# A change to a kernel

A Trainium2 kernel in raw Bass. Each change is traced through the code before it is run; then its result is given, and at the end why.

## The inputs

From the reference program:

~~~python
kernel_name = 'mk_xattn_ffn_d2_seqx_r8_6976c0'
~~~

The reference program's inputs, by name, type and shape:

~~~text
x: float32 [32, 128, 128]
ctx_1024: float32 [32, 120, 128]
mask_Bx1xSxS2_ik0: int32 [32, 1, 128, 120]
L0_xattn_Wq: float32 [128, 128]
L0_xattn_Wk: float32 [128, 128]
L0_xattn_Wv: float32 [128, 128]
L0_xattn_gru_wih: float32 [384, 128]
L0_xattn_gru_whh: float32 [384, 128]
L0_xattn_gru_bih: float32 [384]
L0_xattn_gru_bhh: float32 [384]
L0_xattn_slot_norm_w: float32 [128]
L0_xattn_input_norm_w: float32 [128]
L0_ffn_W_router: float32 [8, 128]
L0_ffn_b_router: float32 [8]
L0_ffn_experts_inter: float32 [8, 128, 512]
L0_ffn_experts_out: float32 [8, 512, 128]
L1_xattn_W_Q: float32 [128, 128]
L1_xattn_W_K: float32 [128, 128]
L1_xattn_W_V: float32 [128, 128]
L1_xattn_W_O: float32 [128, 128]
L1_ffn_Wr: float32 [128, 8]
L1_ffn_br: float32 [8]
L1_ffn_W1: float32 [8, 128, 512]
L1_ffn_b1: float32 [8, 512]
L1_ffn_W2: float32 [8, 512, 128]
L1_ffn_b2: float32 [8, 128]
~~~

## The kernel

This version passes the check below. Parts that the changes do not touch are left out, as marked.

~~~python
from contextlib import ExitStack
import concourse.bass as bass
from concourse import mybir
F32 = mybir.dt.float32
BF16 = mybir.dt.bfloat16
I32 = mybir.dt.int32
ALU = mybir.AluOpType
ACT = mybir.ActivationFunctionType
AX = mybir.AxisListType.X
B, S, D = 32, 128, 128
M = 120
G = 4
SLOTS = 2
NG = B // G // SLOTS
ITERS = 3
E, HID = 8, 512
# ... lines 17 to 19 left out
ROWS = E * CAP0
CT = CAP0 // 128
H, DK = 16, 8
HG = 4
BIG = 1.0e30
EPS_LN, EPS_RMS = 1e-5, 1e-6
STOP = 9
def build(nc, t, out):
    ctx = ExitStack()
    with ctx:
        def sb(name, shape, dt=F32, of=ctx):
            return of.enter_context(nc.sbuf_tensor(name, shape, dt))
        def sem(name):
            return ctx.enter_context(nc.semaphore(name))
        def sems(names):
            return {n: sem("s_" + n) for n in names.split()}
        rows_d = [nc.dram_tensor(f"rows{l}", [ROWS, D], F32, kind="Internal").ap() for l in range(2)]
        res_d = [nc.dram_tensor(f"res{l}", [ROWS, D], F32, kind="Internal").ap() for l in range(2)]
        bank = [ctx.enter_context(nc.psum_tensor(f"bank{i}", [128, 512], F32)) for i in range(8)]
        bank4 = None
        ident = sb("ident", [128, 128])
        ident_bf = sb("ident_bf", [128, 128], BF16)
# ... lines 42 to 48 stand in the diff
        eps_ln = sb("eps_ln", [128, G])
        eps_rms = sb("eps_rms", [128, G])
# ... lines 51 to 54 left out
        wT = sb("wT", [128, 11, D])
        mT = sb("mT", [128, D])
        wr = [sb(f"wr{l}", [128, E]) for l in range(2)]
        br = [sb(f"br{l}", [128, E]) for l in range(2)]
# ... lines 59 to 62 left out
        gbi = sb("gbi", [128, 3])
        gbh = sb("gbh", [128, 3])
# ... lines 65 to 71 stand in the diff
        def per(name, shape, dt=F32, of=ctx):
            return [sb(f"{name}{s}", shape, dt, of) for s in range(SLOTS)]
# ... lines 74 to 81 left out
        g1 = sb("g1", [128, B])
        eight = sb("eight", [128, B, E])
        chain = sb("chain", [128, E, B])
        base = [sb(f"base{l}", [128, E, B]) for l in range(2)]
# ... lines 86 to 89 left out
        w1 = per("w1", [128, HID])
        w2 = per("w2", [128, HC, D])
        hT = per("hT", [128, HC, CAP0])
        va = per("va", [M, H, DK + 1])
# ... lines 94 to 96 left out
        cT = per("cT", [128, G, M], of=early)
# ... lines 98 to 100 left out
        st = per("st", [128, G * 6], of=early)
        mv = per("mv", [128, G, 2], of=early)
        pw = per("pw", [128, G], of=early)
# ... lines 104 to 106 left out
        mx = per("mx", [M, G], of=early)
# ... lines 108 to 115 left out
        ex = per("ex", [M, G, S], of=early)
# ... lines 117 to 121 left out
        uu = per("uu", [128, G * S], of=early)
        early.close()
# ... lines 124 to 133 stand in the diff
        rsa = per("rsa", [128, 1])
        ha = per("ha", [128, D])
        haT = per("haT", [128, S])
# ... lines 137 to 150 stand in the diff
        setup_ev = sem("setup_ev")
        setup_m = sem("setup_m")
        setup_done = sem("setup_done")
# ... lines 154 to 171 stand in the diff
        c_v = t["ctx_1024"].rearrange("(g b) m d -> g m b d", b=G)
        out_v = out.rearrange("b s d -> s b d")
        base_v = [r.rearrange("(p r) d -> p (r d)", p=128) for r in rows_d]
        res_v = [r.rearrange("(e c p) d -> e p c d", e=E, p=128) for r in res_d]
# ... lines 176 to 188 stand in the diff
                at = (W_V, W_QQ, W_KK, W_VV, W_OO)[k]
                sp.dma_start(raw[:, at, :], t[name]).then_inc(w_in, 16)
# ... lines 191 to 195 left out
            sp.dma_start(wr[1][:, :], t["L1_ffn_Wr"]).then_inc(w_in, 16)
# ... lines 197 to 214 left out
            def experts_sp(l):
# ... lines 216 to 231 left out
                with sp.Fori(1, E // SLOTS) as i:
# ... lines 233 to 236 left out
                for s in range(SLOTS):
                    store(E // SLOTS - 1, s)
# ... lines 239 to 259 stand in the diff
            pool.memset(ones_bf[:, :], 1.0).then_inc(k_pool, 1)
            pool.memset(minus_half[:, :], -0.5).then_inc(k_pool, 1)
            pool.memset(eps_ln[:, :], EPS_LN).then_inc(k_pool, 1)
            pool.memset(eps_rms[:, :], EPS_RMS).then_inc(k_pool, 1)
            pool.memset(ones_row[:, :], 1.0).then_inc(k_pool, 1)
            for s in range(SLOTS):
                pool.memset(v_s[s][:, :, D:D + 1], 1.0).then_inc(k_pool, 1)
            pool.wait_ge(k_pool, 8)
            pool.affine_select(out=ident[:, :], in_=ident[:, :], compare_op=ALU.not_equal, fill=1.0,
                               base=0, pattern=[[-1, 128]], channel_multiplier=1).then_inc(k_pool, 1)
            pool.affine_select(out=before[:, :], in_=ones_bf[:, :], compare_op=ALU.is_gt, fill=0.0,
                               base=0, pattern=[[1, 128]], channel_multiplier=-1).then_inc(k_pool, 1)
# ... lines 272 to 275 left out
            pool.iota(base_i[:, :, :], pattern=[[CAP0, E], [CAP1, B]], base=0, channel_multiplier=0).then_inc(k_pool, 1)
            pool.wait_ge(k_pool, 13)
            pool.tensor_copy(base[1][:, :, :], base_i[:, :, :]).then_inc(k_pool, 1)
            pool.memset(chain[:, :, :], 1.0).then_inc(k_pool, 1)
            pool.wait_ge(k_pool, 15)
            pool.memset(chain[:, :, 0:1], 0.0).then_inc(k_pool, 1)
            for e in range(E):
# ... lines 283 to 294 stand in the diff
                pool.tensor_tensor(mid[0:rows, :], src, eps[0:rows, :], ALU.add).then_inc(A[s_mid], 1)
                pool.wait_ge(A[s_mid], n)
                pool.tensor_tensor(dst[0:rows, :], mid[0:rows, :], minus_half[0:rows, :], ALU.pow).then_inc(A[s_dst], 1)
            with pool.Fori(0, NG) as i:
# ... lines 299 to 330 left out
            def dispatch(l):
                f = F
                pool.wait_ge(f["slot"], l + 1)
                if l:
                    pool.wait_ge(C["keep"], B)
                else:
                    pool.wait_ge(A["f_keep"], B // G)
                pool.wait_ge(zeroed, 16 * 2 * (ROWS // 128 // CT))
                for b in range(B):
                    for k in range(2):
# ... lines 341 to 373 stand in the diff
            act.wait_ge(setup_T, 1)
            for j in range(4):
                act.activation(wT[:, j, :], bank[0][:, j * D:(j + 1) * D], ACT.Identity,
                               **({"scale": win[:, 0:1]} if j == 0 else {}))
# ... lines 378 to 438 left out
            def experts_act(l):
# ... lines 440 to 442 left out
                with act.Fori(0, E // SLOTS) as i:
                    for s in range(SLOTS):
# ... lines 445 to 447 left out
                        act.activation(xeT[s][:, 512:CAP0], bank[1][:, 0:D], ACT.Identity).then_inc(f["Tev"], 1)
                        for c in range(HC):
                            act.wait_ge(f["h"], n * HC - (HC - 1 - c))
                            bias = {"bias": b1T[:, bass.ds((i * SLOTS + s) * HC + c, 1)]} if l else {}
                            act.activation(hT[s][:, c, CAP0 // 2:CAP0], bank[3 + 2 * (c % 2)][:, 0:CAP0 // 2],
                                           ACT.Relu, **bias).then_inc(f["hevA"], 1)
                        act.wait_ge(f["y"], n)
# ... lines 455 to 504 stand in the diff
            pe.wait_ge(w_in, 16 * NWD)
            pe.wait_ge(k_pool, K_POOL)
            for j in range(11):
                pe.transpose(bank[j // 4][:, (j % 4) * D:(j % 4 + 1) * D], raw[:, j, :], ident[:, :])
            pe.transpose(bank[3][:, 0:E], small[:, :], ident[0:E, 0:E])
            pe.transpose(bank[3][:, 32:64], b1raw[:, :], ident[0:32, 0:32])
            pe.matmul(bank[3][:, 128:256], wqk[:, 1, :], wqk[:, 0, :], start=True, stop=True).then_inc(setup_T, 1)
            pe.wait_ge(setup_ev, 1)
            with pe.Fori(0, NG) as i:
                for s in range(SLOTS):
                    n = occ1(i, s)
                    b0, b1, b2, b3 = bank[4 * s:4 * s + 4]
# ... lines 517 to 520 left out
                for s in range(SLOTS):
                    n = occ1(i, s)
                    b0, b1, b2, b3 = bank[4 * s:4 * s + 4]
# ... lines 524 to 533 left out
                for it in range(ITERS):
                    for s in range(SLOTS):
                        n = occ(i, it, s)
                        b0, b1, b2, b3 = bank[4 * s:4 * s + 4]
# ... lines 538 to 608 left out
            def experts_pe(l):
# ... lines 610 to 615 left out
                with pe.Fori(0, E // SLOTS) as i:
                    for s in range(SLOTS):
# ... lines 618 to 633 left out
                        pe.wait_ge(f["hevA"], n * HC)
                        for r in range(CT):
                            o = bank[6 + r // 4][:, (r % 4) * D:(r % 4 + 1) * D]
                            if l:
                                pe.matmul(o, ones_row[:, :], b2r[:, bass.ds((i * SLOTS + s) * D, D)], start=True, stop=False)
                            for c in range(HC):
                                last = pe.matmul(o, hT[s][:, c, r * 128:(r + 1) * 128], w2[s][:, c, :],
# ... lines 641 to 737 stand in the diff
            dve.wait_ge(w_in, 16 * NWD)
            dve.tensor_tensor(gb2[:, :], gbi[:, 0:2], gbh[:, 0:2], ALU.add).then_inc(setup_m, 1)
            dve.wait_ge(setup_m, 1)
            dve.tensor_scalar(gb2[:, :], gb2[:, :], 0.5, None, ALU.mult).then_inc(setup_m, 1)
            dve.tensor_scalar(wslot[:, :], wslot[:, :], float(D) ** -0.5, None, ALU.mult).then_inc(setup_m, 1)
            dve.wait_ge(setup_m, 3)
            dve.wait_ge(k_pool, K_POOL)
            dve.tensor_reduce(band[:, :], ident[:, :].rearrange("p (c j d) -> p j c d", j=HG, d=DK), AX.XY, ALU.add).then_inc(setup_m, 1)
            def ln(src, s, n, st_n, mv_n, rr_n, ln_n):
# ... lines 747 to 849 left out
                def step(ins):
                    steps[0] += 1
                    ins.then_inc(f["dd"], 1)
                    dve.wait_ge(f["dd"], steps[0])
# ... lines 854 to 879 left out
                dve.tensor_copy(gx[:, :], g1[:, :]).then_inc(f["pos"], 1)
# ... lines 881 to 891 left out
                dve.tensor_scalar(gv[:, :, :], gp[:, :, :], cap, float(2 * ROWS), ALU.is_ge, ALU.mult).then_inc(f["tot"], 1)
# ... lines 893 to 905 left out
                dve.tensor_copy(g1[:, :], gx[:, :]).then_inc(f["slot"], 1)
            def experts_dve(l):
                f = F
                with dve.Fori(0, E // SLOTS) as i:
                    for s in range(SLOTS):
                        n = occ1(i, s) + l * E
                        for c in range(HC):
                            dve.wait_ge(f["h"], n * HC - (HC - 1 - c))
                            if l:
                                last = dve.tensor_scalar(hT[s][:, c, 0:CAP0 // 2], bank[2 + 2 * (c % 2)][:, 0:CAP0 // 2],
                                                         b1T[:, bass.ds((i * SLOTS + s) * HC + c, 1)], 0.0, ALU.add, ALU.max)
                            else:
                                last = dve.tensor_scalar(hT[s][:, c, 0:CAP0 // 2], bank[2 + 2 * (c % 2)][:, 0:CAP0 // 2],
                                                         0.0, None, ALU.max)
                            last.then_inc(f["hevD"], 1)
# ... lines 921 to 1014 stand in the diff
        'L0_ffn_experts_out', 'L1_xattn_W_Q', 'L1_xattn_W_K', 'L1_xattn_W_V', 'L1_xattn_W_O', 'L1_ffn_Wr',
# ... lines 1016 to 1031 left out
~~~

## The check

Each version is built for the chip and then run in the instruction-level simulator with its race detector on. The run must end, and the outputs must be finite and agree with the reference within bounds. A version can fail by a data race, a semaphore race, a deadlock, NaN or inf, wrong values, a read of memory that it has not written, or a refusal by the build. The simulator fills memory that was never written with NaN and refuses most reads of bytes that still belong to an earlier tile.

## Change 1, to the kernel above

~~~diff
--- before.py
+++ after.py
@@ -42,7 +42,6 @@
         ones_bf = sb("ones_bf", [128, 128], BF16)
         before = sb("before", [128, 128], BF16)
         ones_row = sb("ones_row", [1, 128])
-        head_sel = sb("head_sel", [48, H, M], BF16)
         band = sb("band", [128, HG])
         iota_e = sb("iota_e", [128, E])
         minus_half = sb("minus_half", [128, G])
@@ -65,7 +64,9 @@
         gb2 = sb("gb2", [128, 2])
         xs = sb("xs", [128, B, D])
         hs = sb("hs", [128, B, D])
-        yk = sb("yk", [128, B * 2, D])
+        ye = sb("ye", [128, E * CT, D])
+        yg = [sb(f"yg{s}", [128, 2, D]) for s in range(SLOTS)]
+        pick = [sb(f"pick{s}", [128, 2], I32) for s in range(SLOTS)]
         lg = sb("lg", [128, B, E])
         gate = sb("gate", [128, 2, B])
         slot_i = sb("slot_i", [128, 2, B], I32)
@@ -124,10 +125,8 @@
         ca = per("ca", [M, D])
         mk = per("mk", [128, M], I32)
         mb = per("mb", [128, M], BF16)
-        mbT = per("mbT", [M, S], BF16)
         caT = per("caT", [128, M])
         kb = per("kb", [128, HG, M])
-        xa = per("xa", [128, D])
         sta = per("sta", [128, 6])
         mva = per("mva", [128, 2])
         pwa = per("pwa", [128, 1])
@@ -137,14 +136,18 @@
         qT = per("qT", [128, S])
         mxa = per("mxa", [128, H])
         nm = per("nm", [128, H])
-        nr = per("nr", [128, H])
-        nmp = per("nmp", [128, 3, H], BF16)
-        nmT = per("nmT", [3 * H, S], BF16)
+        pr = per("pr", [128, H, M])
         pT = per("pT", [M, H * S])
         den = per("den", [128, H])
         rden = per("rden", [128, H])
         oa = per("oa", [128, D])
         oT = per("oT", [128, S])
+        stb = per("stb", [128, 6])
+        mvb = per("mvb", [128, 2])
+        pwb = per("pwb", [128, 1])
+        rsb = per("rsb", [128, 1])
+        hb = per("hb", [128, D])
+        hbT = per("hbT", [128, S])
         w_in = sem("w_in")
         k_pool = sem("k_pool")
         setup_T = sem("setup_T")
@@ -154,18 +157,18 @@
         zeroed = sem("zeroed")
         stored = sem("stored")
         F = {k: sem(f"f_{k}") for k in
-             ("d dd ex pos posr tot slot scat w0 w1 in0 in1 T Tev h hevD hevA y yevD yevA out gath").split()}
+             ("d dd ex pos posr tot slot scat w0 w1 in0 in1 T Tev h hevD hevA y yevD yevA out").split()}
         route_steps = [0]
         C = {k: sem("c_" + k) for k in
-             ("in0 in1 x1 x2 st mv pw rr ln T Tev q qev cT cTev k kev v vev mb mbT mbTev s mx nm hi r1 mid lo "
-              "nT nTev p ex pv den rd o oT oTev w x3 st2 mv2 pw2 rr2 ln2 keep T2 T2ev lg lgev").split()}
+             ("in0 in1 g0 g1 pick x1 x2 st mv pw rr ln T Tev kqv kqev vev mb s mx nm sub ex pt pev pv den rd o "
+              "oT oTev w x3 st2 mv2 pw2 rr2 ln2 keep T2 T2ev lg lgev").split()}
         Z = {k: sem("z_" + k) for k in "a b".split()}
         A = sems("ctx_in0 x_in0 ctx_in1 x_in1 ctx_ms ctx_rr ctx_T ctx_Tev ctx_G ctx_Gev ctx_V ctx_Vev "
                  "x_st x_mv x_rr x_ln x_T x_Tev "
                  "i_tok i_ms i_pw i_rr i_sn i_snT i_snTev i_sc i_mx i_nb i_ex i_rm i_vr i_u i_cs i_ci i_ut "
                  "i_uT i_uTev i_hn i_r i_z i_xn i_tr i_tz i_r2 i_q i_q2 i_n i_z2 i_d i_v i_s "
                  "f_T f_x f_st f_mv f_pw f_rr f_ln f_T2 f_T2ev f_lg f_lgev f_keep x_pw ctx_pw")
-        K_POOL = 31
+        K_POOL = 29
         block = ctx.enter_context(nc.Block())
         W_V, W_IH, W_HH, W_QQ, W_KK, W_VV, W_OO = 0, 1, 4, 7, 8, 9, 10
         x_v = t["x"].rearrange("(g b) s d -> g s b d", b=G)
@@ -176,13 +179,25 @@
         rows_v = [r.rearrange("(e c p) d -> e p c d", e=E, p=128) for r in rows_d]
         w1_v = (t["L0_ffn_experts_inter"], t["L1_ffn_W1"])
         w2_v = [w.rearrange("e (c p) d -> e p c d", p=128) for w in (t["L0_ffn_experts_out"], t["L1_ffn_W2"])]
-        ye = yk[:, 0:E * CT, :]
         mask_v = t["mask_Bx1xSxS2_ik0"].rearrange("b a s m -> (b a) s m")
         NWD = 19
         def occ(i, it, s, per_turn=ITERS):
             return i * (per_turn * SLOTS) + it * SLOTS + s + 1
         def occ1(i, s):
             return i * SLOTS + s + 1
+        FIRST, LAST = -3, B + 2
+        def batch_of(i, s, k):
+            return i * SLOTS + s + k, (s + k) % SLOTS, i + (s + k) // SLOTS
+        def inside(b):
+            return not isinstance(b, int) or 0 <= b < B
+        def pipeline(eng, step):
+            for b in range(FIRST, 2 * SLOTS):
+                step(b // SLOTS, b % SLOTS)
+            with eng.Fori(2, (B - 3) // SLOTS) as i:
+                for s in range(SLOTS):
+                    step(i, s)
+            for b in range((B - 3) // SLOTS * SLOTS, LAST + 1):
+                step(b // SLOTS, b % SLOTS)
         @block.sync
         def _(sp):
             for k, name in enumerate(("L0_xattn_Wv", "L1_xattn_W_Q", "L1_xattn_W_K", "L1_xattn_W_V", "L1_xattn_W_O")):
@@ -239,21 +254,24 @@
             sp.wait_ge(Z["a"], 1)
             for l in range(2):
                 for j in range(ROWS // 128 // CT):
-                    sp.dma_start(base_v[l][:, j * CT * D:(j + 1) * CT * D], yk[:, 0:CT, :].rearrange("p c d -> p (c d)")).then_inc(zeroed, 16)
+                    sp.dma_start(base_v[l][:, j * CT * D:(j + 1) * CT * D], ye[:, 0:CT, :].rearrange("p c d -> p (c d)")).then_inc(zeroed, 16)
             experts_sp(0)
             for s in range(SLOTS):
                 sp.dma_start(ca[s][:, :], t["ctx_1024"][s]).then_inc(C[f"in{s}"], 16)
                 sp.dma_start(mk[s][:, :], mask_v[s]).then_inc(C[f"in{s}"], 16)
-            with sp.Fori(1, B // SLOTS) as i:
-                for s in range(SLOTS):
-                    sp.wait_ge(C["cT"], occ1(i - 1, s))
-                    sp.wait_ge(C["mb"], occ1(i - 1, s))
-                    sp.dma_start(ca[s][:, :], t["ctx_1024"][bass.ds(i * SLOTS + s, 1)].rearrange("a m d -> m (a d)")).then_inc(C[f"in{s}"], 16)
-                    sp.dma_start(mk[s][:, :], mask_v[bass.ds(i * SLOTS + s, 1)].rearrange("a q m -> q (a m)")).then_inc(C[f"in{s}"], 16)
+            def step(i, s):
+                b, v, turn = batch_of(i, s, 3)
+                if inside(b) and (not isinstance(b, int) or b >= SLOTS):
+                    sp.wait_ge(C["T"], b - 1)
+                    sp.wait_ge(C["mb"], b - 1)
+                    sp.dma_start(ca[v][:, :], t["ctx_1024"][bass.ds(b, 1)].rearrange("a m d -> m (a d)")).then_inc(C[f"in{v}"], 16)
+                    sp.dma_start(mk[v][:, :], mask_v[bass.ds(b, 1)].rearrange("a q m -> q (a m)")).then_inc(C[f"in{v}"], 16)
+            pipeline(sp, step)
             experts_sp(1)
-            sp.wait_ge(Z["b"], B // G)
-            sp.dma_start(out_v, xs[:, :, :]).then_inc(stored, 16)
-            sp.wait_ge(stored, 16)
+            with sp.Fori(0, B // G) as i:
+                sp.wait_ge(Z["b"], (i + 1) * G)
+                sp.dma_start(out_v[:, bass.ds(i * G, G), :], xs[:, bass.ds(i * G, G), :]).then_inc(stored, 16)
+            sp.wait_ge(stored, 16 * (B // G))
         @block.gpsimd
         def _(pool):
             pool.memset(ident[:, :], 0.0).then_inc(k_pool, 1)
@@ -283,12 +301,9 @@
                 pool.memset(eight[:, :, e:e + 1], float(E - e)).then_inc(k_pool, 1)
             for s in range(SLOTS):
                 pool.memset(va[s][:, :, DK:DK + 1], 1.0).then_inc(k_pool, 1)
-            pool.memset(head_sel[:, :, :], 0.0).then_inc(k_pool, 1)
-            for a in range(3):
-                pool.wait_ge(k_pool, 27 + a)
-                pool.affine_select(out=head_sel[:, :, :], in_=head_sel[:, :, :], compare_op=ALU.not_equal, fill=1.0,
-                                   base=-H * a, pattern=[[-1, H], [0, M]], channel_multiplier=1).then_inc(k_pool, 1)
-            pool.memset(yk[:, :, :], 0.0).then_inc(Z["a"], 1)
+            for s in range(SLOTS):
+                pool.memset(yg[s][:, :, :], 0.0).then_inc(k_pool, 1)
+            pool.memset(ye[:, :, :], 0.0).then_inc(Z["a"], 1)
             pool.tensor_copy(ident_bf[:, :], ident[:, :]).then_inc(k_pool, 1)
             def power(src, dst, rows, n, s_src, s_mid, mid, s_dst, eps):
                 pool.wait_ge(A[s_src], n)
@@ -341,33 +356,48 @@
                         pool.indirect_dma_start(out=rows_d[l], out_offset=bass.IndirectOffsetOnAxis(ap=slot_i[:, k, b:b + 1], axis=0),
                                                 in_=hs[:, b, :], in_offset=None, bounds_check=ROWS - 1,
                                                 oob_is_err=False).then_inc(f["scat"], 16)
-            def collect(l):
-                f = F
-                pool.wait_ge(f["out"], 16 * E * (l + 1))
-                for b in range(B):
-                    for k in range(2):
-                        pool.indirect_dma_start(out=yk[:, 2 * b + k, :], out_offset=None, in_=res_d[l],
-                                                in_offset=bass.IndirectOffsetOnAxis(ap=slot_i[:, k, b:b + 1], axis=0),
-                                                bounds_check=ROWS - 1, oob_is_err=False).then_inc(f["gath"], 16)
-            def power1(s, n, s_src, s_mid, s_dst):
+            def fetch(l, b, v):
+                pool.tensor_copy(pick[v][:, :].unsqueeze(2), slot_i[:, :, bass.ds(b, 1)]).then_inc(C["pick"], 1)
+                pool.to_reg(l * B + b + 1)
+                pool.wait_ge(k_pool, K_POOL)
+                pool.wait_ge(C["pick"], l * B + b + 1)
+                for k in range(2):
+                    pool.indirect_dma_start(out=yg[v][:, k, :], out_offset=None, in_=res_d[l],
+                                            in_offset=bass.IndirectOffsetOnAxis(ap=pick[v][:, k:k + 1], axis=0),
+                                            bounds_check=ROWS - 1, oob_is_err=False).then_inc(C[f"g{v}"], 16)
+            def power1(n, src, mid, dst, s_src, s_mid, s_dst):
                 pool.wait_ge(C[s_src], n)
-                pool.tensor_tensor(pwa[s][:, :], mva[s][:, 1:2], eps_ln[:, 0:1], ALU.add).then_inc(C[s_mid], 1)
+                pool.tensor_tensor(mid[:, :], src[:, 1:2], eps_ln[:, 0:1], ALU.add).then_inc(C[s_mid], 1)
                 pool.wait_ge(C[s_mid], n)
-                pool.tensor_tensor(rsa[s][:, :], pwa[s][:, :], minus_half[:, 0:1], ALU.pow).then_inc(C[s_dst], 1)
+                pool.tensor_tensor(dst[:, :], mid[:, :], minus_half[:, 0:1], ALU.pow).then_inc(C[s_dst], 1)
+            def step(i, s):
+                b, v, turn = batch_of(i, s, 3)
+                if inside(b):
+                    pool.to_reg(b)
+                    if not isinstance(b, int) or b >= SLOTS:
+                        pool.wait_ge(C["x2"], b - 1)
+                        pool.wait_ge(C[f"g{v}"], 32 * turn)
+                    fetch(0, b, v)
+                b, v, turn = batch_of(i, s, 2)
+                if inside(b):
+                    power1(b + 1, mva[v], pwa[v], rsa[v], "mv", "pw", "rr")
+                b, v, turn = batch_of(i, s, -2)
+                if inside(b):
+                    power1(b + 1, mvb[v], pwb[v], rsb[v], "mv2", "pw2", "rr2")
+                    pool.wait_ge(C["ln2"], b + 1)
+                    pool.tensor_copy(hs[:, bass.ds(b, 1), :], hb[v][:, :].unsqueeze(1)).then_inc(C["keep"], 1)
             dispatch(0)
-            collect(0)
-            with pool.Fori(0, B // SLOTS) as i:
-                for s in range(SLOTS):
-                    power1(s, occ1(i, s), "mv", "pw", "rr")
-                for s in range(SLOTS):
-                    power1(s, occ1(i, s), "mv2", "pw2", "rr2")
-                for s in range(SLOTS):
-                    n = occ1(i, s)
-                    pool.wait_ge(C["ln2"], n)
-                    pool.tensor_copy(xs[:, bass.ds(i * SLOTS + s, 1), :], xa[s][:, :].unsqueeze(1))
-                    pool.tensor_copy(hs[:, bass.ds(i * SLOTS + s, 1), :], ha[s][:, :].unsqueeze(1)).then_inc(C["keep"], 1)
+            pool.wait_ge(F["out"], 16 * E)
+            pipeline(pool, step)
             dispatch(1)
-            collect(1)
+            pool.wait_ge(F["out"], 16 * E * 2)
+            for s in range(SLOTS):
+                fetch(1, s, s)
+            with pool.Fori(1, B // SLOTS) as i:
+                for s in range(SLOTS):
+                    pool.wait_ge(Z["b"], occ1(i - 1, s))
+                    pool.wait_ge(C[f"g{s}"], 32 * (B // SLOTS + i))
+                    fetch(1, i * SLOTS + s, s)
         @block.scalar
         def _(act):
             act.wait_ge(w_in, 16 * NWD)
@@ -455,50 +485,44 @@
                         act.activation(ye[:, bass.ds((i * SLOTS + s) * CT, HC), :],
                                        bank[6][:, :].rearrange("p (c d) -> p c d", c=HC), ACT.Identity).then_inc(f["yevA"], 1)
             experts_act(0)
-            with act.Fori(0, B // SLOTS) as i:
-                for s in range(SLOTS):
-                    n = occ1(i, s)
-                    mi = bank[6 + s]
-                    act.wait_ge(C["cT"], n)
-                    act.activation(caT[s][:, :], mi[:, 0:M], ACT.Identity).then_inc(C["cTev"], 1)
-                for s in range(SLOTS):
-                    n = occ1(i, s)
-                    mi = bank[6 + s]
-                    act.wait_ge(C["k"], n)
+            def exponentials(i, s, g):
+                b, v, turn = batch_of(i, s, 0)
+                if inside(b):
+                    act.wait_ge(C["sub"], b * 4 + g + 1)
+                    act.activation(pr[v][:, HG * g:HG * g + HG, :], pr[v][:, HG * g:HG * g + HG, :], ACT.Exp).then_inc(C["ex"], 1)
+            def keep_pT(i, s, g):
+                b, v, turn = batch_of(i, s, -1)
+                if inside(b):
+                    act.wait_ge(C["pt"], b * 4 + g + 1)
+                    act.activation(pT[v][:, g * 512:(g + 1) * 512], bank[4 + g % 2][0:M, :], ACT.Identity).then_inc(C["pev"], 1)
+            def step(i, s):
+                exponentials(i, s, 0)
+                keep_pT(i, s, 0)
+                b, v, turn = batch_of(i, s, 1)
+                if inside(b):
+                    act.wait_ge(C["T"], b + 1)
+                    act.activation(caT[v][:, :], bank[6][:, 0:M], ACT.Identity)
+                    act.activation(haT[v][:, :], bank[6][:, D:2 * D], ACT.Identity).then_inc(C["Tev"], 1)
+                exponentials(i, s, 1)
+                keep_pT(i, s, 1)
+                if inside(b):
+                    act.wait_ge(C["kqv"], b + 1)
+                    act.activation(qT[v][:, :], bank[6][:, D:2 * D], ACT.Identity)
                     for j in range(HG):
-                        last = act.activation(kb[s][:, j, :], mi[:, 0:M], ACT.Identity, scale=band[:, j:j + 1])
-                    last.then_inc(C["kev"], 1)
-                for s in range(SLOTS):
-                    n = occ1(i, s)
-                    mi = bank[6 + s]
-                    act.wait_ge(C["mbT"], n)
-                    act.activation(mbT[s][:, :], mi[0:M, :].bitcast(BF16)[:, 0:S], ACT.Identity).then_inc(C["mbTev"], 1)
-                for s in range(SLOTS):
-                    n = occ1(i, s)
-                    act.wait_ge(C["T"], n)
-                    act.activation(haT[s][:, :], bank[6 + s][:, 0:S], ACT.Identity).then_inc(C["Tev"], 1)
-                for s in range(SLOTS):
-                    n = occ1(i, s)
-                    act.wait_ge(C["q"], n)
-                    act.activation(qT[s][:, :], bank[6 + s][:, 0:S], ACT.Identity).then_inc(C["qev"], 1)
-                for s in range(SLOTS):
-                    n = occ1(i, s)
-                    act.wait_ge(C["nT"], n)
-                    act.activation(nmT[s][:, :], bank[6 + s][0:3 * H, :].bitcast(BF16)[:, 0:S], ACT.Identity).then_inc(C["nTev"], 1)
-                for s in range(SLOTS):
-                    for hf in range(2):
-                        act.wait_ge(C["p"], occ1(i, s) * 2 - 1 + hf)
-                        for j in range(2):
-                            last = act.activation(pT[s][:, (2 * hf + j) * 512:(2 * hf + j + 1) * 512], bank[4 + j][0:M, :], ACT.Exp)
-                        last.then_inc(C["ex"], 1)
-                for s in range(SLOTS):
-                    n = occ1(i, s)
-                    act.wait_ge(C["oT"], n)
-                    act.activation(oT[s][:, :], bank[6 + s][:, 0:S], ACT.Identity).then_inc(C["oTev"], 1)
-                for s in range(SLOTS):
-                    n = occ1(i, s)
-                    act.wait_ge(C["T2"], n)
-                    act.activation(haT[s][:, :], bank[6 + s][:, 0:S], ACT.Identity).then_inc(C["T2ev"], 1)
+                        last = act.activation(kb[v][:, j, :], bank[6][:, 0:M], ACT.Identity, scale=band[:, j:j + 1])
+                    last.then_inc(C["kqev"], 1)
+                exponentials(i, s, 2)
+                b, v, turn = batch_of(i, s, -2)
+                if inside(b):
+                    act.wait_ge(C["oT"], b + 1)
+                    act.activation(oT[v][:, :], bank[6][:, 0:S], ACT.Identity).then_inc(C["oTev"], 1)
+                keep_pT(i, s, 2)
+                exponentials(i, s, 3)
+                keep_pT(i, s, 3)
+                if inside(b):
+                    act.wait_ge(C["T2"], b + 1)
+                    act.activation(hbT[v][:, :], bank[6][:, 0:S], ACT.Identity).then_inc(C["T2ev"], 1)
+            pipeline(act, step)
             experts_act(1)
         @block.tensor
         def _(pe):
@@ -641,97 +665,87 @@
                                                  start=(c == 0 and not l), stop=(c == HC - 1))
                         last.then_inc(f["y"], 1)
             experts_pe(0)
-            with pe.Fori(0, B // SLOTS) as i:
-                for s in range(SLOTS):
-                    pe.wait_ge(C[f"in{s}"], 32 * (i + 1))
-                    pe.transpose(bank[6 + s][:, 0:M], ca[s][:, :], ident[0:M, 0:M]).then_inc(C["cT"], 1)
-                for s in range(SLOTS):
-                    n = occ1(i, s)
-                    mi = bank[6 + s]
-                    pe.wait_ge(C["cTev"], n)
-                    pe.matmul(mi[:, 0:M], wT[:, W_KK, :], caT[s][:, :], start=True, stop=True).then_inc(C["k"], 1)
-                for s in range(SLOTS):
-                    n = occ1(i, s)
-                    mi = bank[6 + s]
-                    pe.wait_ge(C["kev"], n)
-                    pe.matmul(mi[0:M, 0:D], caT[s][:, :], wT[:, W_VV, :], start=True, stop=True).then_inc(C["v"], 1)
-                for s in range(SLOTS):
-                    n = occ1(i, s)
-                    mi = bank[6 + s]
-                    pe.wait_ge(C["vev"], n)
-                    pe.wait_ge(C["mb"], n)
-                    pe.transpose(mi[0:M, :].bitcast(BF16)[:, 0:S], mb[s][:, :], ident_bf[:, :]).then_inc(C["mbT"], 1)
-                for s in range(SLOTS):
-                    n = occ1(i, s)
-                    pe.wait_ge(C["mbTev"], n)
-                    pe.wait_ge(C["ln"], n)
-                    pe.transpose(bank[6 + s][:, 0:S], ha[s][:, :], ident[:, :]).then_inc(C["T"], 1)
-                for s in range(SLOTS):
-                    pe.wait_ge(C["Tev"], occ1(i, s))
-                    pe.matmul(bank[6 + s][:, 0:S], wT[:, W_QQ, :], haT[s][:, :], start=True, stop=True).then_inc(C["q"], 1)
-                for s in range(SLOTS):
-                    n = occ1(i, s)
-                    pe.wait_ge(C["qev"], n)
-                    if s:
-                        pe.wait_ge(C["mx"], n - 1)
-                    for g in range(4):
-                        pe.matmul(bank[g][:, 0:HG * M], qT[s][32 * g:32 * g + 32, :],
-                                  kb[s][32 * g:32 * g + 32, :, :].rearrange("p j m -> p (j m)"), start=True, stop=False)
-                    for g in range(4):
-                        last = pe.matmul(bank[g][:, 0:HG * M], ident_bf[:, :],
-                                         mb[s][:, :].unsqueeze(1).to_broadcast([128, HG, M]), start=False, stop=True)
-                    last.then_inc(C["s"], 1)
-                for s in range(SLOTS):
-                    n = occ1(i, s)
-                    pe.to_reg(n)
-                    pe.wait_ge(k_pool, K_POOL)
-                    pe.wait_ge(C["lo"], n)
-                    pe.transpose(bank[6 + s][0:3 * H, :].bitcast(BF16)[:, 0:S], nmp[s][:, :, :].rearrange("p a h -> p (a h)"),
-                                 ident_bf[:, :]).then_inc(C["nT"], 1)
-                for s in range(SLOTS):
-                    n = occ1(i, s)
-                    pe.wait_ge(C["nTev"], n)
-                    for hf in range(2):
-                        if s or hf:
-                            pe.wait_ge(C["ex"], n * 2 - 2 + hf)
-                        for j in range(2):
-                            g = 2 * hf + j
-                            pe.matmul(bank[4 + j][0:M, :], ident_bf[0:M, 0:M],
-                                      mbT[s][:, :].unsqueeze(1).to_broadcast([M, HG, S]), start=True, stop=False,
-                                      skip_group_check=True)
-                        for j in range(2):
-                            g = 2 * hf + j
-                            for h in range(HG):
-                                pe.matmul(bank[4 + j][0:M, h * S:(h + 1) * S], head_sel[:, HG * g + h, :], nmT[s][:, :],
-                                          start=False, stop=False, skip_group_check=True)
-                        for h in range(HG):
-                            for j in range(2):
-                                g = 2 * hf + j
-                                last = pe.matmul(bank[4 + j][0:M, h * S:(h + 1) * S], kb[s][32 * g:32 * g + 32, h, :],
-                                                 qT[s][32 * g:32 * g + 32, :], start=False, stop=True, skip_group_check=True)
-                        last.then_inc(C["p"], 1)
-                for s in range(SLOTS):
-                    n = occ1(i, s)
-                    mi = bank[6 + s]
-                    pe.wait_ge(C["ex"], n * 2)
-                    for h in range(H):
-                        last = pe.matmul(mi[:, h * (DK + 1):(h + 1) * (DK + 1)], pT[s][:, h * S:(h + 1) * S], va[s][:, h, :],
+            def scores(i, s, g):
+                b, v, turn = batch_of(i, s, 0)
+                if inside(b):
+                    if g == 0:
+                        pe.wait_ge(C["kqev"], b + 1)
+                        pe.wait_ge(C["mb"], b + 1)
+                    if not isinstance(b, int) or b:
+                        pe.wait_ge(C["sub"], b * 4 + g - 3)
+                    pe.matmul(bank[g][:, 0:HG * M], qT[v][32 * g:32 * g + 32, :],
+                              kb[v][32 * g:32 * g + 32, :, :].rearrange("p j m -> p (j m)"), start=True, stop=False)
+                    pe.matmul(bank[g][:, 0:HG * M], ident_bf[:, :], mb[v][:, :].unsqueeze(1).to_broadcast([128, HG, M]),
+                              start=False, stop=True).then_inc(C["s"], 1)
+            def turned(i, s, g):
+                b, v, turn = batch_of(i, s, -1)
+                if inside(b):
+                    pe.wait_ge(C["ex"], b * 4 + g + 1)
+                    for h in range(HG):
+                        last = pe.transpose(bank[4 + g % 2][0:M, h * S:(h + 1) * S], pr[v][:, HG * g + h, :], ident[:, :])
+                    last.then_inc(C["pt"], 1)
+            def products(i, s, k, g):
+                b, v, turn = batch_of(i, s, k)
+                if inside(b):
+                    pe.wait_ge(C["pev"], b * 4 + g + 1)
+                    for h in range(HG * g, HG * g + HG):
+                        last = pe.matmul(bank[7][:, h * (DK + 1):(h + 1) * (DK + 1)], pT[v][:, h * S:(h + 1) * S], va[v][:, h, :],
                                          start=True, stop=True)
-                    last.then_inc(C["pv"], 1)
-                for s in range(SLOTS):
-                    pe.wait_ge(C["o"], occ1(i, s))
-                    pe.transpose(bank[6 + s][:, 0:S], oa[s][:, :], ident[:, :]).then_inc(C["oT"], 1)
-                for s in range(SLOTS):
-                    pe.wait_ge(C["oTev"], occ1(i, s))
-                    pe.matmul(bank[6 + s][:, 0:D], oT[s][:, :], wT[:, W_OO, :], start=True, stop=True).then_inc(C["w"], 1)
-                for s in range(SLOTS):
-                    pe.wait_ge(C["ln2"], occ1(i, s))
-                    pe.transpose(bank[6 + s][:, 0:S], ha[s][:, :], ident[:, :]).then_inc(C["T2"], 1)
-                for s in range(SLOTS):
-                    pe.wait_ge(C["T2ev"], occ1(i, s))
-                    pe.matmul(bank[6 + s][:, 0:E], haT[s][:, :], wr[1][:, :], start=True, stop=True).then_inc(C["lg"], 1)
-                for s in range(SLOTS):
-                    pe.wait_ge(C["lgev"], occ1(i, s))
+                    if g == 3:
+                        last.then_inc(C["pv"], 1)
+            def step(i, s):
+                scores(i, s, 0)
+                b, v, turn = batch_of(i, s, -3)
+                if inside(b):
+                    pe.wait_ge(C["T2ev"], b + 1)
+                    pe.matmul(bank[6][:, 0:E], hbT[v][:, :], wr[1][:, :], start=True, stop=True).then_inc(C["lg"], 1)
+                products(i, s, -2, 3)
+                turned(i, s, 0)
+                b1, v1, turn1 = batch_of(i, s, 1)
+                if inside(b1):
+                    if inside(b):
+                        pe.wait_ge(C["lgev"], b + 1)
+                    pe.wait_ge(C[f"in{v1}"], 32 * (turn1 + 1))
+                    pe.wait_ge(C["ln"], b1 + 1)
+                    pe.transpose(bank[6][:, 0:M], ca[v1][:, :], ident[0:M, 0:M])
+                    pe.transpose(bank[6][:, D:2 * D], ha[v1][:, :], ident[:, :]).then_inc(C["T"], 1)
+                scores(i, s, 1)
+                turned(i, s, 1)
+                b0, v0, turn0 = batch_of(i, s, 0)
+                if inside(b1):
+                    pe.wait_ge(C["Tev"], b1 + 1)
+                    pe.matmul(bank[6][:, 0:M], wT[:, W_KK, :], caT[v1][:, :], start=True, stop=True)
+                    last = pe.matmul(bank[6][:, D:2 * D], wT[:, W_QQ, :], haT[v1][:, :], start=True, stop=True)
+                if inside(b0):
+                    if not inside(b1):
+                        pe.wait_ge(C["lgev"], b + 1)
+                    last = pe.matmul(bank[6][0:M, 2 * D:3 * D], caT[v0][:, :], wT[:, W_VV, :], start=True, stop=True)
+                if inside(b1) or inside(b0):
+                    last.then_inc(C["kqv"], 1)
+                scores(i, s, 2)
+                b, v, turn = batch_of(i, s, -2)
+                if inside(b):
+                    if inside(b1):
+                        pe.wait_ge(C["kqev"], b1 + 1)
+                    if inside(b0):
+                        pe.wait_ge(C["vev"], b0 + 1)
+                    elif b:
+                        pe.wait_ge(C["lgev"], b)
+                    pe.wait_ge(C["o"], b + 1)
+                    pe.transpose(bank[6][:, 0:S], oa[v][:, :], ident[:, :]).then_inc(C["oT"], 1)
+                products(i, s, -1, 0)
+                products(i, s, -1, 1)
+                if inside(b):
+                    pe.wait_ge(C["oTev"], b + 1)
+                    pe.matmul(bank[6][:, 0:D], oT[v][:, :], wT[:, W_OO, :], start=True, stop=True).then_inc(C["w"], 1)
+                turned(i, s, 2)
+                scores(i, s, 3)
+                turned(i, s, 3)
+                products(i, s, -1, 2)
+                if inside(b):
+                    pe.wait_ge(C["ln2"], b + 1)
+                    pe.transpose(bank[6][:, 0:S], hb[v][:, :], ident[:, :]).then_inc(C["T2"], 1)
+            pipeline(pe, step)
             experts_pe(1)
         @block.vector
         def _(dve):
@@ -921,94 +935,94 @@
                         dve.wait_ge(f["y"], n)
                         dve.tensor_copy(ye[:, bass.ds((i * SLOTS + s) * CT + HC, 1), :],
                                         bank[7][:, 0:D].unsqueeze(1)).then_inc(f["yevD"], 1)
-            def scaled(k, b, x):
-                return dict(in0=yk[:, bass.ds(2 * b + k, 1), :].rearrange("p a d -> p (a d)"),
-                            scalar=gate[:, k, bass.ds(b, 1)], in1=x, op0=ALU.mult, op1=ALU.add)
+            def scaled(k, b, v, x):
+                return dict(in0=yg[v][:, k, :], scalar=gate[:, k, bass.ds(b, 1)], in1=x, op0=ALU.mult, op1=ALU.add)
+            def kept(b):
+                return xs[:, bass.ds(b, 1), :].rearrange("p a d -> p (a d)")
+            def stats(b, st, mv, s_x, s_st, s_mv):
+                dve.to_reg(b + 1)
+                dve.wait_ge(k_pool, K_POOL)
+                dve.wait_ge(C[s_x], b + 1)
+                dve.bn_stats(st[:, :], kept(b)).then_inc(C[s_st], 1)
+                dve.wait_ge(k_pool, K_POOL)
+                dve.wait_ge(C[s_st], b + 1)
+                dve.bn_aggr(mv[:, :], st[:, :]).then_inc(C[s_mv], 1)
+            def shifted(i, s, g):
+                b, v, turn = batch_of(i, s, 0)
+                if inside(b):
+                    n = b * 4 + g + 1
+                    sc = bank[g][:, 0:HG * M].rearrange("p (h m) -> p h m", h=HG)
+                    hd = slice(HG * g, HG * g + HG)
+                    dve.wait_ge(C["s"], n)
+                    dve.tensor_reduce(mxa[v][:, hd], sc, AX.X, ALU.max).then_inc(C["mx"], 1)
+                    dve.wait_ge(C["mx"], n)
+                    dve.tensor_scalar(nm[v][:, hd], mxa[v][:, hd], -BIG / 10, None, ALU.max).then_inc(C["nm"], 1)
+                    dve.wait_ge(C["nm"], n)
+                    dve.tensor_tensor(pr[v][:, hd, :], sc, nm[v][:, hd].unsqueeze(2).to_broadcast([128, HG, M]),
+                                      ALU.subtract).then_inc(C["sub"], 1)
+            def step(i, s):
+                shifted(i, s, 0)
+                b, v, turn = batch_of(i, s, -3)
+                if inside(b):
+                    dve.wait_ge(C["lg"], b + 1)
+                    dve.tensor_tensor(lg[:, bass.ds(b, 1), :], bank[6][:, 0:E].unsqueeze(1),
+                                      br[1][:, :].unsqueeze(1), ALU.add).then_inc(C["lgev"], 1)
+                b, v, turn = batch_of(i, s, -2)
+                if inside(b):
+                    o = bank[7][:, 0:H * (DK + 1)].rearrange("p (h d) -> p h d", h=H)
+                    dve.wait_ge(C["pv"], b + 1)
+                    dve.tensor_scalar(den[v][:, :].unsqueeze(2), o[:, :, DK:DK + 1], 1.0e-30, None, ALU.max).then_inc(C["den"], 1)
+                    dve.wait_ge(C["den"], b + 1)
+                    dve.reciprocal(rden[v][:, :], den[v][:, :]).then_inc(C["rd"], 1)
+                    dve.wait_ge(C["rd"], b + 1)
+                    dve.tensor_tensor(oa[v][:, :].rearrange("p (h d) -> p h d", h=H), o[:, :, 0:DK],
+                                      rden[v][:, :].unsqueeze(2).to_broadcast([128, H, DK]), ALU.mult).then_inc(C["o"], 1)
+                shifted(i, s, 1)
+                b, v, turn = batch_of(i, s, 1)
+                if inside(b):
+                    dve.wait_ge(C[f"in{v}"], 32 * (turn + 1))
+                    dve.tensor_scalar(mb[v][:, :], mk[v][:, :], 0.0, -BIG, ALU.is_equal, ALU.mult).then_inc(C["mb"], 1)
+                b, v, turn = batch_of(i, s, 0)
+                if inside(b):
+                    dve.wait_ge(C["kqv"], b + 2)
+                    dve.tensor_copy(va[v][:, :, 0:DK], bank[6][0:M, 2 * D:3 * D].rearrange("p (h d) -> p h d", h=H)).then_inc(C["vev"], 1)
+                b, v, turn = batch_of(i, s, 2)
+                if inside(b):
+                    dve.wait_ge(C[f"g{v}"], 32 * (turn + 1))
+                    dve.scalar_tensor_tensor(out=kept(b), **scaled(0, b, v, kept(b))).then_inc(C["x1"], 1)
+                    dve.wait_ge(C["x1"], b + 1)
+                    dve.scalar_tensor_tensor(out=kept(b), **scaled(1, b, v, kept(b))).then_inc(C["x2"], 1)
+                    stats(b, sta[v], mva[v], "x2", "st", "mv")
+                shifted(i, s, 2)
+                b, v, turn = batch_of(i, s, -2)
+                if inside(b):
+                    dve.wait_ge(C["w"], b + 1)
+                    dve.tensor_tensor(kept(b), bank[6][:, 0:D], kept(b), ALU.add).then_inc(C["x3"], 1)
+                    stats(b, stb[v], mvb[v], "x3", "st2", "mv2")
+                shifted(i, s, 3)
+                b2, v2, turn2 = batch_of(i, s, 2)
+                if inside(b2):
+                    dve.wait_ge(C["mv"], b2 + 1)
+                    dve.wait_ge(C["rr"], b2 + 1)
+                    dve.tensor_scalar(ha[v2][:, :], kept(b2), mva[v2][:, 0:1], rsa[v2][:, :],
+                                      ALU.subtract, ALU.mult).then_inc(C["ln"], 1)
+                if inside(b):
+                    dve.wait_ge(C["mv2"], b + 1)
+                    dve.wait_ge(C["rr2"], b + 1)
+                    dve.tensor_scalar(hb[v][:, :], kept(b), mvb[v][:, 0:1], rsb[v][:, :],
+                                      ALU.subtract, ALU.mult).then_inc(C["ln2"], 1)
             route(0, B // G)
             experts_dve(0)
-            dve.wait_ge(F["gath"], 16 * 2 * B)
-            with dve.Fori(0, B // SLOTS) as i:
-                def ln1(s, st_n, mv_n, x_n):
-                    n = occ1(i, s)
-                    dve.to_reg(n)
-                    dve.wait_ge(C[x_n], n)
-                    dve.bn_stats(sta[s][:, :], xa[s][:, :]).then_inc(C[st_n], 1)
-                    dve.wait_ge(k_pool, K_POOL)
-                    dve.wait_ge(C[st_n], n)
-                    dve.bn_aggr(mva[s][:, :], sta[s][:, :]).then_inc(C[mv_n], 1)
-                def ln1_out(s, rr_n, ln_n, mv_n):
-                    n = occ1(i, s)
-                    dve.wait_ge(C[rr_n], n)
-                    dve.wait_ge(C[mv_n], n)
-                    dve.tensor_scalar(ha[s][:, :], xa[s][:, :], mva[s][:, 0:1], rsa[s][:, :], ALU.subtract, ALU.mult).then_inc(C[ln_n], 1)
-                for s in range(SLOTS):
-                    n = occ1(i, s)
-                    b = i * SLOTS + s
-                    dve.scalar_tensor_tensor(out=xa[s][:, :], **scaled(0, b, xs[:, bass.ds(b, 1), :].rearrange("p a d -> p (a d)"))).then_inc(C["x1"], 1)
-                    dve.wait_ge(C["x1"], n)
-                    dve.scalar_tensor_tensor(out=xa[s][:, :], **scaled(1, b, xa[s][:, :])).then_inc(C["x2"], 1)
-                    ln1(s, "st", "mv", "x2")
-                    dve.wait_ge(C[f"in{s}"], 32 * (i + 1))
-                    dve.tensor_scalar(mb[s][:, :], mk[s][:, :], 0.0, -BIG, ALU.is_equal, ALU.mult).then_inc(C["mb"], 1)
-                for s in range(SLOTS):
-                    ln1_out(s, "rr", "ln", "mv")
-                for s in range(SLOTS):
-                    n = occ1(i, s)
-                    dve.wait_ge(C["v"], n)
-                    dve.tensor_copy(va[s][:, :, 0:DK], bank[6 + s][0:M, 0:D].rearrange("p (h d) -> p h d", h=H)).then_inc(C["vev"], 1)
-                for s in range(SLOTS):
-                    n = occ1(i, s)
-                    dve.wait_ge(C["s"], n)
-                    for g in range(4):
-                        last = dve.tensor_reduce(mxa[s][:, HG * g:HG * g + HG], bank[g][:, 0:HG * M].rearrange("p (h m) -> p h m", h=HG),
-                                                 AX.X, ALU.max)
-                    last.then_inc(C["mx"], 1)
-                    dve.wait_ge(C["mx"], n)
-                    dve.tensor_scalar(nm[s][:, :], mxa[s][:, :], -BIG / 10, -1.0, ALU.max, ALU.mult).then_inc(C["nm"], 1)
-                    dve.wait_ge(C["nm"], n)
-                    dve.tensor_copy(nmp[s][:, 0, :], nm[s][:, :]).then_inc(C["hi"], 1)
-                    dve.wait_ge(C["hi"], n)
-                    dve.tensor_tensor(nr[s][:, :], nm[s][:, :], nmp[s][:, 0, :], ALU.subtract).then_inc(C["r1"], 1)
-                    dve.wait_ge(C["r1"], n)
-                    dve.tensor_copy(nmp[s][:, 1, :], nr[s][:, :]).then_inc(C["mid"], 1)
-                    dve.wait_ge(C["mid"], n)
-                    dve.tensor_tensor(nmp[s][:, 2, :], nr[s][:, :], nmp[s][:, 1, :], ALU.subtract).then_inc(C["lo"], 1)
-                for s in range(SLOTS):
-                    n = occ1(i, s)
-                    o = bank[6 + s][:, 0:H * (DK + 1)].rearrange("p (h d) -> p h d", h=H)
-                    dve.wait_ge(C["pv"], n)
-                    dve.tensor_scalar(den[s][:, :].unsqueeze(2), o[:, :, DK:DK + 1], 1.0e-30, None, ALU.max).then_inc(C["den"], 1)
-                    dve.wait_ge(C["den"], n)
-                    dve.reciprocal(rden[s][:, :], den[s][:, :]).then_inc(C["rd"], 1)
-                    dve.wait_ge(C["rd"], n)
-                    dve.tensor_tensor(oa[s][:, :].rearrange("p (h d) -> p h d", h=H), o[:, :, 0:DK],
-                                      rden[s][:, :].unsqueeze(2).to_broadcast([128, H, DK]), ALU.mult).then_inc(C["o"], 1)
-                for s in range(SLOTS):
-                    n = occ1(i, s)
-                    dve.wait_ge(C["w"], n)
-                    dve.tensor_tensor(xa[s][:, :], bank[6 + s][:, 0:D], xa[s][:, :], ALU.add).then_inc(C["x3"], 1)
-                    ln1(s, "st2", "mv2", "x3")
-                for s in range(SLOTS):
-                    ln1_out(s, "rr2", "ln2", "mv2")
-                for s in range(SLOTS):
-                    n = occ1(i, s)
-                    dve.wait_ge(C["lg"], n)
-                    dve.wait_ge(C["keep"], n)
-                    dve.tensor_tensor(lg[:, bass.ds(i * SLOTS + s, 1), :], bank[6 + s][:, 0:E].unsqueeze(1),
-                                      br[1][:, :].unsqueeze(1), ALU.add).then_inc(C["lgev"], 1)
+            pipeline(dve, step)
             route(1, B)
             experts_dve(1)
-            dve.wait_ge(F["gath"], 2 * 16 * 2 * B)
-            with dve.Fori(0, B // G) as i:
-                for k in range(2):
-                    for j in range(G):
-                        b = i * G + j
-                        x = xs[:, bass.ds(b, 1), :].rearrange("p a d -> p (a d)")
-                        last = dve.scalar_tensor_tensor(out=x, **scaled(k, b, x))
-                    if k == 0:
-                        last.then_inc(setup_done, 1)
-                        dve.wait_ge(setup_done, i + 1)
-                last.then_inc(Z["b"], 1)
+            with dve.Fori(0, B // SLOTS) as i:
+                for s in range(SLOTS):
+                    b = i * SLOTS + s
+                    dve.wait_ge(C[f"g{s}"], 32 * (B // SLOTS + i + 1))
+                    dve.scalar_tensor_tensor(out=kept(b), **scaled(0, b, s, kept(b))).then_inc(C["x1"], 1)
+                    dve.wait_ge(C["x1"], B + b + 1)
+                    dve.scalar_tensor_tensor(out=kept(b), **scaled(1, b, s, kept(b))).then_inc(Z["b"], 1)
 _INS = ['x', 'ctx_1024', 'mask_Bx1xSxS2_ik0', 'L0_xattn_Wq', 'L0_xattn_Wk', 'L0_xattn_Wv', 'L0_xattn_gru_wih',
         'L0_xattn_gru_whh', 'L0_xattn_gru_bih', 'L0_xattn_gru_bhh', 'L0_xattn_slot_norm_w',
         'L0_xattn_input_norm_w', 'L0_ffn_W_router', 'L0_ffn_b_router', 'L0_ffn_experts_inter',
~~~

### Trace

1. Hunks in order.
- Allocations: head_sel, yk, mbT, xa, nr, nmp and nmT go. New are ye, yg[s], pick[s], pr, and stb, mvb, pwb, rsb, hb, hbT.
- Semaphores: gath goes; C gains g0, g1, pick, kqv, kqev, sub, pt, pev. K_POOL goes from 31 to 29.
- batch_of, inside and pipeline: b0 runs from -3 to 34. Steps -3..3 and 28..34 are static; Fori(2, 14) covers 4..27.
- SP: zero source ye, ca/mk loads at offset +3, output stored in groups of G.
- Pool: setup memsets, fetch, power1, hs copy from hb.
- ACT, PE, DVE: pipelined steps. Banks 0-3 hold scores, 4/5 the transposed probabilities, 6 is shared, 7 holds the products.

2. Does K_POOL match? Removed: one head_sel memset and three affine_selects, 4 increments. Added: two yg memsets. 31 - 4 + 2 = 29, which agrees. fetch waits `k_pool, K_POOL` before its gathers write yg. SP waits `Z["a"]` before it reads ye.

3. Loop edges. The loop's extreme batches are 4-3 = 1 and 27+3 = 30, so treating register values as inside is right. For step -3: i = -2, s = 1, k = 3 gives b = 0, v = 0, turn = -2+2 = 0.

4. Counts. kqv increments once per step where b1 or b0 is inside: step -1 gives 1, step b gives b+2. ACT waits b1+1 = b0+2 and DVE waits b+2; both agree, and step 31 gives 33 through the V matmul. g{v} gains 32 per fetch; DVE waits 32*(turn+1). In layer 1 each slot starts at 512 = 32*16, and the waits 32*(16+i+1) fit. pick counts l*B+b+1. x1 continues at B+b+1. Z["b"] reaches 32 = 8*G.

5. ca/mk reload for batch b waits `C["T"], b - 1` and `C["mb"], b - 1`, the readers of batch b-2. The in{v} increments of b thus follow those waits, and both readers waited on in{v} for b-2 first. yg[v] refill waits `C["x2"], b - 1` and the earlier gather's full count, which also frees pick[v].

6. Bank 6 within step t, in PE order.
- lg matmul waits T2ev(t-3), ACT's last read. DVE's x3 read of that batch precedes ln2, which T2 waited for.
- T transposes wait lgev. K/Q/V matmuls wait Tev.
- oT transpose waits kqev, vev and o. The W matmul waits oTev. T2 waits ln2, which follows x3 on DVE.
- In the prologue, step 0's T overwrites bank 6 after ACT's kb/qT reads of step -1; scores(0,0) waits `C["kqev"], b + 1` earlier on PE. At step 1, T follows scores(1,0), which waits kqev 2; vev(0) precedes shifted(0,2..3) and ln(1+1) on DVE, and PE waits `C["ln"], b1 + 1`. These close.

7. Do two readers meet in bank 6 after kqv? ACT: `act.wait_ge(C["kqv"], b + 1)`, then reads `bank[6][:, D:2 * D]` and four times `bank[6][:, 0:M]`, all 128 partitions. DVE: `dve.wait_ge(C["kqv"], b + 2)`, then reads `bank[6][0:M, 2 * D:3 * D]`, partitions 0..119. At step 0 both wait for kqv ≥ 2. ACT's preceding work is exponentials g=1, waiting on sub 2; DVE's preceding work is shifted g=1 and mb. No line makes DVE wait on kqev, or ACT on vev. Both engines are released by one increment and read the same bank on the same quadrants. The Trainium skill, "PSUM — Partial Sum Buffer", states that a ScalarE read beside a VectorE read of one bank and quadrant raises PSUM_COLLISION, at disjoint columns too, with wrong data read. The removed code ordered these: the V matmul waited kev, and each bank had one reader at a time. This conflict is open in steps 0..30.

8. Banks 4/5: does turned wait for ACT's evacuation? turned(b, g) waits only `C["ex"], b * 4 + g + 1` and writes bank[4 + g % 2].
- g=2 overwrites bank 4 read by keep_pT g=0: products(-1,0) and (-1,1) come earlier on PE and wait pev b*4+1 and b*4+2. Closed, for g=3 too.
- g=0 of batch t-1 overwrites bank 4 read by keep_pT(t-2, 2): products(-1,2) of the previous step waited for it.
- g=1 overwrites bank 5 read by keep_pT(t-2, 3): products(-2,3) waits pev (t-2)*4+4 at the head of the step. These hold.

9. Bank 7. products(-1,0) for batch t-1 writes columns that DVE reads for batch t-2. `pe.wait_ge(C["o"], b + 1)` sits before it. Each matmul is start and stop on its own columns, so a start clears bits only, and nothing accumulates. Columns from g=0..2 keep their data until g=3 lands the next step.

10. pr[v]. shifted(t, g) writes pr of slot v, last read by turned(t-2, g) in step t-1. DVE waits s(t, g); scores(t, g) comes later on PE than those transposes, and the Trainium skill, "TensorE: Matmul & The Clock Gate", gives matmuls in-order completion. ACT's in-place Exp waits sub; the Exp of t-2 precedes through ex, turned, s.

11. va[v] for batch t is written in step t after kqv; its last reader, products(t-2, 3), is earlier on PE in step t than the kqv matmul. pT[v] rewritten for t-1 waits pt, later than products(t-3, 3) of step t-1. caT[v1] written at step t for t+1 was last read by the V matmul of t-1 in step t-1, before T. ha[v2] for t+2 is written at the end of step t; its reader T(t) ran in step t-1, ordered through s(t,3). mb for t+1 follows shifted(t,1), after scores(t-1,3).

12. hb[v] and hs. Pool copies hb[v] for b after ln2. DVE rewrites hb[v] for b+2 after `C["rr2"], b + 1`, produced on Pool two steps later, after Pool's waits on mv2 and pw2. The copy's own completion is signalled only on keep, and the old `dve.wait_ge(C["keep"], n)` is gone. The order then rests on later Pool instructions on the same partitions. This is a possible second race, first at batch 2, step 4.

13. Deadlock? In step t Pool needs x2(t+1) from step t-1, then mv(t+2), mv2(t-2) and ln2. DVE gives mv and mv2 before it waits rr and rr2. DVE's x3 waits w, which waits oTev; ACT's oT follows exponentials 2, needing sub(t,2), issued before the w wait. PE's turned(0) precedes T, and ACT's keep_pT 0 precedes its T wait. T2 needs ln2, after shifted 3, needing scores 3, earlier on PE. No cycle appears.

14. Space and values. yk at 64*512 = 32768 bytes per partition becomes ye at E*CT*512 = 20480 with CT = 5, and pr takes 2*7680 of the bytes that `early.close()` frees, so the need does not grow. The score form exp(s - max(mx, -BIG/10)) matches the old one. Skipped gathers leave finite stale yg; whether gate is zero there lies in lines left out.

15. Weighing. The counts agree, and the write-after-read chains of steps 5 to 11 close. The unordered ACT and DVE reads of bank 6 in step 7 exist in every schedule from step 0 and rank first; the hb write of step 12 is possible and later. The doubt is whether a read beside a read is reported as a bank conflict, in which case a pass remains open. The forecast is a data race of the PSUM bank-conflict kind.

Verdict before the run: it fails with a data race (chance of passing: 36 in 100).

### Result

The version failed with a data race.

~~~text
PsumBankConflict: PSUM bank conflict (core 0): Activation READ(bank6) and the earlier DVE READ(bank6) both use PSUM bank 6, partitions 0-31, and nothing orders them: the earlier instruction is DVE instruction #833 and engine Activation is only synchronized with DVE instructions through #831.
Prior Instruction I-4013 : DVE TensorCopy wait:S[c_kqv]>=2 out=[dt.float32@va0_set:[[144, 120], [9, 16], [1, 8]]] in=[dt.float32@bank6_set+256:[[512, 120], [1, 128]]]  update:S[c_vev]++1
Current Instruction I-1633 : ACT Activation wait:S[c_kqv]>=2 out=[dt.float32@qT1_set:[[128, 128], [1, 128]]] in=[dt.float32@bank6_set+128:[[512, 128], [1, 128]], 0, 1, 0] func=ActivationFunctionType.Identity 
~~~

## Trying a fix

Step 7 of the trace found this. I-4013 is DVE's `va0` copy and I-1633 is ACT's `qT1` copy; both wait only for `c_kqv` >= 2. DVE must wait for `kqev`, except at batch 31, where no such read exists.

~~~diff
--- before.py
+++ after.py
@@ -986,4 +986,6 @@
                 if inside(b):
                     dve.wait_ge(C["kqv"], b + 2)
+                    if inside(b + 1):
+                        dve.wait_ge(C["kqev"], b + 2)
                     dve.tensor_copy(va[v][:, :, 0:DK], bank[6][0:M, 2 * D:3 * D].rearrange("p (h d) -> p h d", h=H)).then_inc(C["vev"], 1)
                 b, v, turn = batch_of(i, s, 2)
~~~

ACT's last `kb` read now precedes the `va` copy, and ACT's next bank 6 read follows it through PE's `vev` or `ln` wait. `kqev` reaches 32, so batch 31 must skip the wait, which the guard does. ACT reaches `kqev` needing only `sub` of group 1 from that step, already issued, so no cycle appears. A hidden fault around `hb` or in left-out lines is the remaining doubt; a pass is favoured. Chance of passing: 78 in 100.

The patched version passed the check.

The run confirms that the `kqev` wait ends the reported conflict; the patched version was not run on a chip. The patch cures the fault, giving up only the overlap of ACT's reads with DVE's `va` copy and what follows it. Having ACT wait on `vev` was another place. The forecast's "needing only `sub` of group 1" is false: ACT also needs `sub` of group 0 and, through PE's T transposes, `lgev`; DVE issues both before the copy.

## Why change 1 failed

The rule comes from the Trainium skill, "PSUM — Partial Sum Buffer": two engines must not access one bank and quadrant at once, reads and disjoint columns included. In the earlier kernel the V matmul waited on `kev`, so ACT had finished before DVE read.

By that page a chip would be harmed where the reads overlap: PSUM_COLLISION, status 1004, and wrong data read.

The trace in hindsight. Step 7 decided it, with the right pair, bank, step and count. The result settles step 15's doubt: a read beside a read is reported as a bank conflict. Step 12's second suspicion, DVE rewriting `hb[v]` without a wait on `keep`, concerns lines the patched version keeps. The checker accepts them there, with the order running through Pool's later `pw2` and `rr2`; this settles nothing about the chip. Step 14 rested on left-out lines: CT = 5 was inferred, and the gate for skipped gathers is not printed.

To carry over. When a change packs several matmul outputs into one PSUM bank behind one semaphore increment, list the engines that wait on it. Accesses by two engines to the same bank and quadrant, reads beside reads and disjoint columns included, need an order between them, direct or through another engine; otherwise let one engine do both.
